# A change to a kernel

A Trainium2 kernel in Tile for eight cores. Each change is traced through the code before it is run; then its result is given, and at the end why.

## The inputs

From the reference program:

~~~python
kernel_name = 'mk_conv_seq_d2_conv_nchw192_914bc8'
~~~

The reference program's inputs, by name, type and shape, before any split over the cores:

~~~text
x: bfloat16 [8, 192, 64, 64]
L0_conv_ln_w: bfloat16 [192]
L0_conv_ln_b: bfloat16 [192]
L0_conv_in_proj_w: bfloat16 [384, 192]
L0_conv_conv_w: bfloat16 [192, 1, 3, 3]
L0_conv_conv_b: bfloat16 [192]
L0_conv_x_proj_w: bfloat16 [4, 20, 192]
L0_conv_dt_proj_w: bfloat16 [4, 192, 12]
L0_conv_dt_proj_b: bfloat16 [4, 192]
L0_conv_A_log: bfloat16 [4, 192, 4]
L0_conv_Ds: bfloat16 [4, 192]
L0_conv_out_norm_w: bfloat16 [192]
L0_conv_out_norm_b: bfloat16 [192]
L0_conv_out_proj_w: bfloat16 [192, 192]
L1_conv_g_w: bfloat16 [96, 192]
L1_conv_g_b: bfloat16 [96]
L1_conv_theta_w: bfloat16 [96, 192]
L1_conv_theta_b: bfloat16 [96]
L1_conv_phi_w: bfloat16 [96, 192]
L1_conv_phi_b: bfloat16 [96]
L1_conv_W_w: bfloat16 [192, 96]
L1_conv_W_b: bfloat16 [192]
~~~

## The kernel

This version passes the check below. Parts that the changes do not touch are left out, as marked.

~~~python
from contextlib import ExitStack
import ml_dtypes
import numpy as np
from concourse import mybir
from concourse.kernels.custom_comms.mesh import tile_mesh_allgather_device
BF = mybir.dt.bfloat16
F32 = mybir.dt.float32
I32 = mybir.dt.int32
AF = mybir.ActivationFunctionType
OP = mybir.AluOpType
AX = mybir.AxisListType
ET = mybir.EngineType
SLOTS = [0, 2, 1, 3]
# ... lines 14 to 16 left out
def _consts():
    c = {}
    c["ident"] = np.eye(128)
    c["ones"] = np.ones((128, 256)) / 192.0
    rep = np.zeros((128, 4, 128))
    for s in range(4):
        for n in range(4):
            for d in range(32):
                rep[32 * s + d, s, 32 * n + d] = 1
    c["rep"] = rep.reshape(128, 512)
    ssum = np.zeros((128, 32))
    for n in range(4):
        for d in range(32):
            ssum[32 * n + d, d] = 1
    c["ssum"] = ssum
    selbc = np.zeros((128, 4, 128))
    for i, (k, r) in enumerate(((0, 12), (0, 16), (2, 12), (2, 16))):
# ... lines 34 to 39 stand in the diff
    c["blk"] = blk
    ua = np.zeros((128, 4, 64))
    for j in range(4):
        for s in range(2):
            for d in range(32):
                ua[32 * j + d, j, 32 * s + d] = 1
    c["ua"] = ua.reshape(128, 256)
    ub = np.zeros((128, 2, 2, 64))
    for h in range(2):
        for j in range(2):
            for s in range(2):
                for d in range(32):
                    ub[64 * h + 32 * j + d, h, j, 32 * s + d] = 1
    c["ub"] = ub.reshape(128, 256)
    return c
def kernel(tc, ins, outs):
    nc = tc.nc
    out = outs[0]
    bf = ml_dtypes.bfloat16
    W = {
        k[3:].replace("conv_", "", 1): v[tuple(slice(None) for _ in v.shape)] for k, v in ins.items() if k != "x"
    }
    xv = ins["x"].rearrange("b c h w -> (b c) (h w)")
    ov = out.rearrange("b c h w -> b c (h w)")
# ... lines 64 to 73 stand in the diff
    C = {}
    o = 0
    for k in cs_:
        C[k] = ctile[:, o : o + cs_[k].shape[1]]
        o += cs_[k].shape[1]
    ident = C["ident"]
    ones = C["ones"].rearrange("p (s m) -> p s m", s=2)
    rep = C["rep"].rearrange("p (k m) -> p k m", k=4)
    selbc = C["selbc"].rearrange("p (k m) -> p k m", k=4)
    ua = C["ua"].rearrange("p (k m) -> p k m", k=4)
    ub = C["ub"].rearrange("p (h j m) -> p h j m", h=2, j=2)
    uA = P.tile([128, 4096], BF, name="uA")
    uB = P.tile([128, 2048], BF, name="uB")
    xdbl = P.tile([128, 4096], BF, name="xdbl")
    zdram = nc.dram_tensor("zscratch", [6, 128, 1024], BF)
    wx = P.tile([128, 2, 128], BF, name="wx")
# ... lines 90 to 93 left out
    wdt = P.tile([128, 6, 4, 32], BF, name="wdt")
    V1 = P.tile([128, 56], F32, name="V1")
    Aneg = P.tile([128, 24], F32, name="Aneg")
    VA = P.tile([128, 2, 8], F32, name="VA")
# ... lines 98 to 107 left out
    dselA = P.tile([128, 128], BF, name="dselA")
    dselB = P.tile([128, 2, 64], BF, name="dselB")
    def full_mm(os_, w, cs, rAs, rB, hs=(0, 1)):
        for o, rA in zip(os_, rAs):
            mm(o, w[:, 0, cs], rA, start=True, stop=False)
        for o, h in zip(os_, hs):
            hr = slice(64 * h, 64 * h + 64)
            mm(o, w[hr, 1, cs], rB[hr, :], start=False, stop=True)
    def halves(p):
        return [p[:, 0:512], p[:, 512:1024]]
    ysball = P.tile([128, 6144], BF, name="ysball")
    ysb = [ysball[:, 1024 * j : 1024 * j + 1024] for j in range(6)]
    xhA = [ysball[:, 2048 + 1024 * i : 3072 + 1024 * i].rearrange("p (h l) -> p h l", h=2) for i in range(4)]
# ... lines 121 to 127 stand in the diff
    QD = top.enter_context(tc.sbuf_pool(name="dt", bufs=2))
# ... lines 129 to 140 stand in the diff
            mm(p[:, 512 * e : 512 * e + 512], selbc[:, 2 * s + w, :], xd(s, 2 * c2 + e), start=True, stop=True)
        copy((Bs, Cs)[w][s][:, 1024 * c2 : 1024 * c2 + 1024], p[:])
    with tc.sbuf_pool(name="pre1", bufs=1) as Q1, tc.sbuf_pool(name="pre", bufs=2) as Q:
        xA, xB, warm = Bs[1], Cs[1][:, 0:2048], Cs[1][:, 2048:2560]
        diag = Cs[2][:, 0:2304].rearrange("p (a t m) -> p a t m", a=2, t=9)
        t_in = [Bs[3][:, 256 * m : 256 * m + 256] for m in range(3)]
        t_q = [Bs[3][:, 768 + 256 * m : 1024 + 256 * m] for m in range(3)]
        winr = Bs[3][:, 1536:2304].rearrange("p (s m) -> p s m", s=2)
        t_w = Bs[3][:, 2304:2496].rearrange("p (s m) -> p s m", s=2)
        t_or = Bs[3][:, 2496:2880].rearrange("p (s m) -> p s m", s=2)
        S3 = Bs[3][0:2, 2880:2976]
        wzrep = Cs[3][:, 0:1536].rearrange("p (s j q d) -> p s j q d", s=2, j=6, q=4)
        wo_t = [Cs[3][:, 1536 + 768 * a : 2304 + 768 * a].rearrange("p (j q d) -> p j q d", j=6, q=4) for a in range(2)]
        wdup = Cs[3][:, 3072:3328].rearrange("p (s m) -> p s m", s=2)
        wo_r = [t.rearrange("p (j c) -> p j c", j=6) for t in (Cs[3][:, 3328:4096], Bs[3][:, 2976:3744])]
# ... lines 156 to 159 left out
        nc.scalar.dma_start(out=ctile[:, 0:384], in_=nc.inline_tensor(call[:, 0:384].copy(), name="cst")[:, :])
        cst = nc.inline_tensor(call[:, 384:].copy(), name="cst2")
# ... lines 162 to 192 left out
        nc.gpsimd.memset(wdt[:], 0.0)
# ... lines 194 to 203 left out
        for r, nm in ((0, "out_norm_w"), (6, "out_norm_b")):
            nc.sync.dma_start(
                out=S1[r : r + 6, :].rearrange("j (q d) -> j q d", q=4),
                in_=W[nm].rearrange("(j d) -> j d", j=6).unsqueeze(1).to_broadcast([6, 4, 32]),
            )
        for s, k in enumerate(SLOTS):
# ... lines 210 to 221 left out
        def tr(o, i):
            n = i.shape[0]
            nc.tensor.transpose(o, i, ident[0:n, 0:n])
        def small():
            return PSY.tile([128, 512], F32, name="sm", tag="y")
        def put(t, rows, dst, col, dup=nc.vector.tensor_copy, evac=nc.vector.tensor_copy):
# ... lines 228 to 231 left out
            evac(
                dst[:, :, col : col + rows], pb[:, 0:256].rearrange("p (s m) -> p s m", s=2)[:, :, 0:rows]
            )
        allm = slice(0, 128)
        fill = []
        mub, cA, cB, sA, sB, rsd = {}, {}, {}, {}, {}, {}
        def M(i):
            p = big()
            full_mm(halves(p), ones, allm, [xAh[:, h, 512 * i : 512 * i + 512] for h in range(2)], xB[:, 512 * i : 512 * i + 512])
            mub[i] = Q.tile([128, 2, 512], BF, name="mub")
            nc.scalar.copy(mub[i][:].rearrange("p h c -> p (h c)"), p[:])
# ... lines 243 to 265 left out
        def I(i):
            pa = big()
            full_mm(halves(pa), win, slice(0, 128), [xhA[i][:, 0, :], xhA[i][:, 1, :]], xhB[i])
            nc.scalar.activation(
# ... lines 270 to 272 left out
                bias=ibias[:, 0:1],
# ... lines 274 to 289 left out
        def vecs(r):
# ... lines 291 to 295 left out
            nc.vector.tensor_copy(VA[:, :, 0:r], VAb[:, :, 0:r])
        def w_in(m, eng=nc.vector):
            if m < 2:
                put(t_in[m], 128, winr, 128 * m)
            else:
                put(t_in[m], 128, winr, 128 * m, nc.gpsimd.tensor_copy, nc.scalar.copy)
            ms = slice(128 * m, 128 * m + 128)
            for s in range(2):
                eng.tensor_scalar(win[:, s, ms], winr[:, s, ms], VA[:, s, 0:1], None, OP.mult)
        def b_in():
# ... lines 306 to 310 left out
            nc.vector.tensor_copy(
                t[:].rearrange("p s (r m) -> p s r m", r=2), winr[:, :, 128:192].unsqueeze(2).to_broadcast([128, 2, 2, 64])
# ... lines 313 to 317 left out
        def w_zrep():
            t = wzrep
            for s in range(2):
                nc.gpsimd.tensor_copy(
                    t[:, s], winr[:, s, 192:384].rearrange("p (j d) -> p j d", j=6).unsqueeze(2).to_broadcast([128, 6, 4, 32])
                )
        def b_z():
            t = wzrep
            p = small()
            for j in range(6):
                mm(p[:, j : j + 1], t[:, 0, j].rearrange("p q d -> p (q d)"), VAb[:, 0, 1:2], start=j == 0, stop=False, skip_group_check=True)
            for j in range(6):
                mm(p[:, j : j + 1], t[0:64, 1, j].rearrange("p q d -> p (q d)"), VAb[0:64, 1, 1:2], start=False, stop=j == 5, skip_group_check=True)
            nc.scalar.copy(zbias[:], p[:, 0:6])
        def taps(a):
            for t9 in range(9):
                nc.gpsimd.tensor_scalar(diag[:, a, t9, :], ident[:], cwf[:, a, t9 : t9 + 1], None, OP.mult)
        def w_x():
            put(t_x, 128, wx, 0, nc.gpsimd.tensor_copy, nc.scalar.copy)
        def w_dt():
# ... lines 338 to 340 left out
            for s, k in enumerate(SLOTS):
                rs = slice(32 * k, 32 * k + 32)
                nc.scalar.copy(wdt[rs, :, s, :], pb[rs, 0:192].rearrange("p (j d) -> p j d", j=6))
        def w_a():
# ... lines 345 to 349 left out
            nc.scalar.copy(V1[:], pb[:, 0:56])
            nc.scalar.activation(Aneg[:], V1[:, 32:56], AF.Exp)
            nc.vector.tensor_scalar(Aneg[:], Aneg[:], -1.0, -1.0e36, OP.mult, OP.max)
        def w_vec():
            pb = small()[:].bitcast(BF)
            tr(pb[0:96, 0:2], S3)
            nc.scalar.copy(V3b[:], pb[0:96, 0:2])
# ... lines 357 to 360 left out
            nc.scalar.copy(wwT[0:96, :], pb[0:96, 0:192])
        def w_q(m):
            put(t_q[m], 96, (wth, wph, wg)[m], 0, nc.gpsimd.tensor_copy, nc.scalar.copy)
        def w_rb():
            for a in range(2):
# ... lines 366 to 371 left out
                nc.scalar.activation(rbias[:, a : a + 1], p[:, 0:1], AF.Identity, bias=VA[:, a, 3:4])
        def w_d():
            nc.vector.reduce_sum(dsum[:], VA[:, :, 4:8], axis=AX.X)
            nc.gpsimd.tensor_scalar(dselA[:], ident[:], dsum[:, 0:1], None, OP.mult)
            nc.gpsimd.tensor_scalar(dselB[:].rearrange("p h c -> p (h c)"), ident[:], dsum[:, 1:2], None, OP.mult)
        def w_copies():
            for a, rows in ((0, 128), (1, 64)):
                nc.gpsimd.tensor_copy(
                    wo_t[a][0:rows],
                    t_or[0:rows, a, :].rearrange("c (j d) -> c j d", j=6).unsqueeze(2).to_broadcast([rows, 6, 4, 32]),
                )
        def w_out(a):
# ... lines 384 to 386 left out
                tr(pb[:, 128 * j : 128 * j + rows], wo_t[a][0:rows, j, :, :].rearrange("c q d -> c (q d)"))
            wo_s = wo_r[a][:, :, 0:rows]
            nc.scalar.copy(wo_s, pb[:, 0:768].rearrange("p (j c) -> p j c", j=6)[:, :, 0:rows])
            for dst, v0 in ((wow, 0), (wob, 6)):
                nc.gpsimd.tensor_tensor(
                    dst[:, :, 128 * a : 128 * a + rows],
                    wo_s,
# ... lines 394 to 399 stand in the diff
            for e in es:
                c = 2 * c2 + e
                for t9 in range(9):
                    dy, dx = divmod(t9, 3)
                    mm(
                        p[:, 512 * e : 512 * e + 512],
                        diag[:, a, t9, :],
                        pad[:, 8 * c + dy : 8 * c + dy + 8, dx : dx + 64],
                        start=t9 == 0,
                        stop=t9 == 8,
                    )
# ... lines 411 to 417 stand in the diff
            for t9 in range(9):
                dy, dx = divmod(t9, 3)
                w, v = cwf[:, a, t9 : t9 + 1], pad[:, r0 + dy : r0 + dy + nr, dx : dx + 64]
                if t9 == 0:
                    eng.tensor_scalar(acc[:], v, w, None, OP.mult)
                else:
# ... lines 424 to 448 stand in the diff
        nc.vector.tensor_copy(warm[0:1, 0:1], p[0:1, 0:1])
        vecs(2)
        M(0)
        w_in(0)
        S(0)
        M(1)
        w_in(1)
# ... lines 456 to 486 left out
        fill += [lambda: w_in(2, nc.gpsimd), w_vec, lambda: (w_zrep(), w_q(0)), lambda: w_q(1), lambda: w_q(2)]
        fill += [lambda: w_out(0), lambda: w_out(1), w_rb, b_z]
        conv(1, 0)
        conv(0, 1)
        silu_ew(0, 40, 8, aA)
        xproj(0)
        conv(0, 2, (0,))
# ... lines 494 to 500 stand in the diff
        conv(0, 3, (0,))
        silu_ew(0, 56, 8, aA2)
        xproj(2)
        xproj(3)
        col_order(2)
        col_order(3)
    with tc.sbuf_pool(name="scan", bufs=2) as Q:
        dts, dtus = {}, {}
        units = []
        for j in range(6):
            for s in range(4):
# ... lines 512 to 526 stand in the diff
            cs = slice(192 + 32 * j, 224 + 32 * j)
            for half in range(2):
                for c in range(2):
                    for q in range(4):
                        i, h = 2 * (q % 2) + c, q // 2
                        o = p[32 * q : 32 * q + 32, 512 * c : 512 * c + 512]
                        hr = slice(64 * h, 64 * h + 64)
                        if half == 0:
# ... lines 535 to 541 stand in the diff
            if c2 == 0:
# ... lines 543 to 629 stand in the diff
            if s == 0 and n == 0:
# ... lines 631 to 670 stand in the diff
                    if j == 5 and c == 1:
                        nc.vector.tensor_copy(o, yp[c][:])
                    else:
                        nc.scalar.copy(o, yp[c][:])
        extra = {u: [] for u in range(-4, NU + 2)}
        for k in range(3):
            extra[9 + 4 * k] += [lambda k=k: (zgate(2 * k), zgate(2 * k + 1))]
        for j in range(1, 6):
            b0 = 8 * (j - 1)
# ... lines 680 to 690 stand in the diff
        th = Bs[3][0:97, :].rearrange("p (i h c) -> p i h c", i=4, h=2)
        ph = uA[0:97, :].rearrange("p (i h c) -> p i h c", i=4, h=2)
        gT = xdbl[:, 0 : 32 * 97].rearrange("p (m o) -> p m o", o=97)
        def A1(h, i):
            return x1A[:, 2048 * h + 512 * i : 2048 * h + 512 * i + 512]
        def B1(i):
            return x1B[:, 512 * i : 512 * i + 512]
        yc = [Cs[0][:, 1024 * j : 1024 * j + 1024] for j in range(4)] + [Bs[1][:, 1024 * j : 1024 * j + 1024] for j in range(2)]
        sq = [Bs[1][:, 2048 + 1024 * j : 3072 + 1024 * j] for j in range(2)] + [
            Cs[1][:, 1024 * j : 1024 * j + 1024] for j in range(4)
        ]
        lv = Bs[2][:, 0:2048].bitcast(F32)
        rs_ = Bs[2][:, 2048:3072]
        mub = Bs[2][:, 3072:4096]
        st = {}
        mus, vars_, pas, pbs = {}, {}, {}, {}
        def reload():
            st["xA"], st["xB"] = dts[4], Bs[0][:, 2048:4096]
            st["zs"] = [dtus[4][:, 1024 * j : 1024 * j + 1024] for j in range(4)]
            st["zs"] += [Bs[0][:, 1024 * j : 1024 * j + 1024] for j in range(2)]
            for j in range(6):
                nc.sync.dma_start(out=st["zs"][j], in_=zdram[j])
            nc.sync.dma_start(out=st["xA"][:], in_=xv[0:128, :])
            for h in range(2):
                nc.sync.dma_start(out=st["xB"][64 * h : 64 * h + 64, :], in_=xv[128:192, 2048 * h : 2048 * h + 2048])
        def shift(i):
            zs = st["zs"]
            c = i % 2
            cs = slice(512 * c, 512 * c + 512)
            hq = [(h, slice(32 * (2 * h + i // 2), 32 * (2 * h + i // 2) + 32)) for h in range(2)]
            xa = st["xA"][:].rearrange("p (h l) -> p h l", h=2)[:, :, 512 * i : 512 * i + 512]
            xb = st["xB"][:, 512 * i : 512 * i + 512]
            p = big()
            for h, qs in hq:
                mm(p[:, 512 * h : 512 * h + 512], ident, xa[:, h, :], start=True, stop=False)
            for j in range(6):
                for h, qs in hq:
                    mm(p[:, 512 * h : 512 * h + 512], wob[qs, j, 0:128], zs[j][qs, cs], start=False, stop=j == 5)
            nc.scalar.copy(xa, p[:].rearrange("p (h l) -> p h l", h=2))
            p = big()
            for h, qs in hq:
                hs = slice(64 * h, 64 * h + 64)
                mm(p[hs, 512 * h : 512 * h + 512], ident[:, hs], xb, start=True, stop=False)
            for j in range(6):
                for h, qs in hq:
                    hs = slice(64 * h, 64 * h + 64)
                    mm(p[hs, 512 * h : 512 * h + 512], wob[qs, j, 128:192], zs[j][qs, cs], start=False, stop=j == 5)
            for h, qs in hq:
                hs = slice(64 * h, 64 * h + 64)
                nc.scalar.copy(xb[hs, :], p[hs, 512 * h : 512 * h + 512])
        def mean(js):
            if js[0] == 0:
                p = big()
                for c in range(2):
                    mus[c] = p[:, 512 * c : 512 * c + 512]
            for c in range(2):
                for j in js:
                    mm(mus[c], C["blk"], ysb[j][:, 512 * c : 512 * c + 512], start=j == 0, stop=j == 5)
            if js[-1] == 5:
                for c in range(2):
                    nc.scalar.copy(mub[:, 512 * c : 512 * c + 512], mus[c])
        def cut(c):
            return slice(512 * c, 512 * c + 512)
        def center(c, act):
            cs = cut(c)
            for j in range(6):
                nc.vector.tensor_tensor(yc[j][:, cs], ysb[j][:, cs], mub[:, cs], OP.subtract)
                if j in act:
                    nc.scalar.activation(sq[j][:, cs], yc[j][:, cs], AF.Square)
                else:
                    nc.vector.tensor_tensor(sq[j][:, cs], yc[j][:, cs], yc[j][:, cs], OP.mult)
        def gate(c, gp):
            for j in range(6):
                eng = nc.gpsimd if j in gp else nc.vector
                eng.tensor_tensor(ysb[j][:, cut(c)], yc[j][:, cut(c)], st["zs"][j][:, cut(c)], OP.mult)
        def var(c):
            cs = cut(c)
            v = PSY.tile([128, 512], F32, name="var", tag="y")
            for j in range(6):
                mm(v[:], C["blk"], sq[j][:, cs], start=j == 0, stop=j == 5)
            nc.scalar.activation(lv[:, cs], v[:], AF.Ln, bias=eps[:])
            nc.scalar.activation(rs_[:, cs], lv[:, cs], AF.Exp, scale=-0.5)
        def scale(c):
            for j in JO:
                nc.vector.tensor_tensor(ysb[j][:, cut(c)], ysb[j][:, cut(c)], rs_[:, cut(c)], OP.mult)
        def tiles(c):
            for i in (c, c + 2):
                for h in range(2):
                    q = 2 * h + i // 2
                    yield i, h, slice(32 * q, 32 * q + 32)
        def startA(c):
            for i in (c, c + 2):
                pas[i] = big()
                for h in range(2):
                    xa = st["xA"][:, 2048 * h + 512 * i : 2048 * h + 512 * i + 512]
                    mm(pas[i][:, 512 * h : 512 * h + 512], ident, xa, start=True, stop=False)
        def startB(c):
            p = big()
            for n, i in enumerate((c, c + 2)):
                pbs[i] = p[:, 512 * n : 512 * n + 512]
                for h in range(2):
                    hs = slice(64 * h, 64 * h + 64)
                    xb = st["xB"][:, 512 * i : 512 * i + 512]
                    mm(pbs[i][hs, :], ident[:, hs], xb, start=True, stop=False, skip_group_check=True)
        def projA(c, w, src, stop):
            for j in JO:
                for i, h, qs in tiles(c):
                    o = pas[i][:, 512 * h : 512 * h + 512]
                    mm(o, w[qs, j, 0:128], src[j][qs, cut(c)], start=False, stop=stop and j == 2)
        def projB(c, w, src, stop):
            for j in JO:
                for i, h, qs in tiles(c):
                    o = pbs[i][64 * h : 64 * h + 64, :]
                    mm(o, w[qs, j, 128:192], src[j][qs, cut(c)], start=False, stop=stop and j == 2, skip_group_check=True)
        JO = (3, 4, 5, 0, 1, 2)
        def residA(c):
            for n, i in enumerate((c, c + 2)):
                o, p = x1Ah[:, :, 512 * i : 512 * i + 512], pas[i][:].rearrange("p (h l) -> p h l", h=2)
                if n == 0:
                    nc.scalar.copy(o, p)
                else:
                    nc.vector.tensor_copy(o, p)
        def residB(c):
            nc.vector.tensor_copy(B1(c), pbs[c])
            nc.scalar.copy(B1(c + 2), pbs[c + 2])
        def heads(i):
            p, p2 = big(), big()
# ... lines 818 to 821 left out
            for w, pp in ((wth, p), (wph, p2)):
                for h in range(2):
                    hr = slice(64 * h, 64 * h + 64)
                    mm(pp[0:96, 512 * h : 512 * h + 512], w[hr, 1, :], B1(i)[hr, :], start=False, stop=True)
            nc.vector.tensor_scalar(th[0:96, i, :, :].rearrange("p h c -> p (h c)"), p[0:96, :], V3[:, 0:1], None, OP.add)
            nc.scalar.copy(ph[0:96, i, :, :].rearrange("p h c -> p (h c)"), p2[0:96, :])
            g = [PSY.tile([128, 512], F32, name="g", tag="y") for h in range(2)]
            for part in range(2):
                for m in range(4):
                    ms = slice(128 * m, 128 * m + 128)
                    for h in range(2):
                        hr = slice(64 * h, 64 * h + 64)
                        o = g[h][:, 96 * m : 96 * m + 96]
                        if part == 0:
                            mm(o, a[h][:, ms], wg[:, 0, :], start=m == 0, stop=False, skip_group_check=True)
                        else:
                            mm(o, B1(i)[hr, ms], wg[hr, 1, :], start=False, stop=m == 3, skip_group_check=True)
            for h in range(2):
                t0 = 8 * i + 4 * h
                o, p = gT[:, t0 : t0 + 4, 0:96], g[h][:, 0:384].rearrange("p (m o) -> p m o", m=4)
                if h:
                    nc.scalar.copy(o, p)
                else:
                    nc.vector.tensor_copy(o, p)
        extra[41] += [reload, lambda: nc.gpsimd.memset(gT[:, :, 96:97], 1.0)]
# ... lines 847 to 890 stand in the diff
        center(0, range(6))
        var(0)
        center(1, (3, 4, 5))
        gate(0, (0, 1, 2))
        startB(0)
        projB(0, wob, st["zs"], False)
        scale(0)
# ... lines 898 to 901 left out
        scale(1)
# ... lines 903 to 913 left out
    with tc.sbuf_pool(name="att2", bufs=2) as Q, tc.sbuf_pool(name="att3", bufs=1) as Q1:
        thf, phf = Bs[3][0:97, :], uA[0:97, :]
# ... lines 916 to 920 left out
        CH = [(256 * c, (0, 1)) for c in range(6)] + [(256 * c, (h,)) for c in (6, 7) for h in range(2)]
        def scores(c, b, kk):
            c0, hs = CH[c]
            w = 256 * len(hs)
            nk = 1024 // w
            p = big()
            for e in range(nk):
                m = key(b * nk + e)
                mm(
                    p[:, w * e : w * e + w],
                    phf[0:kk, 128 * m : 128 * m + 128],
                    th[0:kk, c0 // 512, hs[0] : hs[-1] + 1, c0 % 512 : c0 % 512 + 256],
# ... lines 933 to 935 left out
            e_ = Q.tile([128, 1024], BF, name="e", bufs=4)
            nc.scalar.activation(e_[:], p[:], AF.Exp)
            return e_
        def values(yq, c, b, e_):
            ns = 2 * len(CH[c][1])
            nk, w = 8 // ns, 128 * ns
            for e in range(nk):
                n = b * nk + e
                for s in range(ns):
                    mm(
# ... lines 946 to 950 left out
                        skip_group_check=True,
                    )
        def norm(c, yq):
            c0, hs = CH[c]
            ns = 2 * len(hs)
            yv = yq[:].rearrange("p (s o) -> p s o", s=4)[:, 0:ns, :]
            sm = sums[:, c0 // 64 + 2 * hs[0] :][:, 0:ns]
            nc.vector.tensor_copy(sm.unsqueeze(2), yv[:, :, 96:97])
            rc = Q.tile([128, 4], F32, name="rc")
            nc.vector.reciprocal(rc[:, 0:ns], sm)
            yn = Q.tile([128, 4, 96], BF, name="yn")
            nc.vector.tensor_tensor(
                yn[:, 0:ns, :], yv[:, :, 0:96], rc[:, 0:ns].unsqueeze(2).to_broadcast([128, ns, 96]), OP.mult
            )
            return yn
        def flip(c, yq, yn):
            ns = 2 * len(CH[c][1])
            yb = yq[:].bitcast(BF)
            for s in range(ns):
                nc.tensor.transpose(yb[0:96, 128 * s : 128 * s + 128], yn[:, s, :], ident[:])
            yt = Q.tile([96, 512], BF, name="yt")
            nc.vector.tensor_copy(yt[:, 0 : 128 * ns], yb[0:96, 0 : 128 * ns])
            return yt
        def outA(c, o, yt, mine):
            c0, hs = CH[c]
            w = 256 * len(hs)
            mm(o[:, 0:w], wwT[0:96, 0:128], yt[:, 0:w], start=True, stop=True)
            nc.vector.scalar_tensor_tensor(
# ... lines 979 to 981 left out
                x1Ah[:, hs[0] : hs[-1] + 1, c0 : c0 + 256],
                OP.add,
                OP.add,
            )
        def outB(c, o, yt, mine):
            c0, hs = CH[c]
# ... lines 988 to 990 left out
            rs = slice(64 * hs[0], 64 * hs[-1] + 64)
            nc.vector.scalar_tensor_tensor(
                mine[rs, w : w + 256], o[rs, 0:256], rbias[rs, 1:2], x1B[rs, c0 : c0 + 256], OP.add, OP.add
# ... lines 994 to 996 left out
        def send(c, mine, flagged):
            c0, hs = CH[c]
# ... lines 999 to 1009 left out
            for n, h in enumerate(hs):
                l0 = 2048 * h + c0
# ... lines 1012 to 1019 left out
        def attend(kk, check):
            LAG = 2
            steps = [(c, b) for c, (c0, hs) in enumerate(CH) for b in range(8 * len(hs))]
            es, yqs, st = {}, {}, {}
            todo = {}
            with tc.manual_schedule(engines={ET.PE, ET.Activation}):
                for t in range(len(steps) + LAG + 16):
# ... lines 1027 to 1031 left out
                    if 0 <= v < len(steps):
# ... lines 1033 to 1036 left out
                        if b == 8 * len(CH[c][1]) - 1:
                            late = c >= len(CH) - 2
                            def s1(c=c):
                                st[c] = {"yn": norm(c, yqs[c]), "mine": Q.tile([128, 770], BF, name="mine")}
                            def s2(c=c):
# ... lines 1042 to 1086 left out
~~~

## The check

Each version is built for the chip and then run in the instruction-level simulator with its race detector on. The run must end, and the outputs must be finite and agree with the reference within bounds. A version can fail by a data race, a semaphore race, a deadlock, NaN or inf, wrong values, a read of memory that it has not written, or a refusal by the build. The simulator fills memory that was never written with NaN and refuses most reads of bytes that still belong to an earlier tile. Tile gives a tile its slot at its first write; tiles of one tag take their slots in the order in which the code first writes them, while other ready work may be reordered; a deadlock over slots is found when the kernel is built. The race detector takes semaphore waits and drains, with what follows from them, as order. Queue order serves between TensorE's matmuls and transposes, except in the row-tile case below; on another engine it does not order a compute instruction's write after an earlier compute instruction's read, whatever the distance. It also counts as data races, when nothing orders them, two engines on one PSUM bank and 32-partition quadrant, reads included; two matmuls from different row tiles of one tiling mode into one bank and quadrant; and two Pool instructions in which different Q7 cores both read or both write the same 16 partitions, the cores being counted from each operand's start partition. A wait on an engine's compute instruction covers its earlier compute instructions. Most reads of SBUF or PSUM bytes last written under another tensor's name are refused, padding included.

## Change 1, to the kernel above

~~~diff
--- before.py
+++ after.py
@@ -34,6 +34,11 @@
         for n in range(4):
             selbc[32 * k + r + n, i, 32 * n : 32 * n + 32] = 1
     c["selbc"] = selbc.reshape(128, 512)
+    selcb = np.zeros((128, 128))
+    for i in range(4):
+        for n in range(4):
+            selcb[4 * i + n, 32 * i : 32 * i + 32] = 1
+    c["selcb"] = selcb
     blk = np.zeros((128, 128))
     for q in range(4):
         blk[32 * q : 32 * q + 32, 32 * q : 32 * q + 32] = 1 / 192.0
@@ -64,10 +69,13 @@
     mm = nc.tensor.matmul
     top = ExitStack()
     P = top.enter_context(tc.sbuf_pool(name="pers", bufs=1))
-    PS = top.enter_context(tc.psum_pool(name="psb", bufs=3))
+    PS = top.enter_context(tc.psum_pool(name="psb", bufs=2))
+    PB = top.enter_context(tc.psum_pool(name="pbp", bufs=1))
     PSY = top.enter_context(tc.psum_pool(name="psy", bufs=2))
+    turn = {"n": 0, "of": 3}
     def big():
-        return PS.tile([128, 1024], F32, name="big")
+        turn["n"] += 1
+        return (PB if turn["n"] % turn["of"] == 2 else PS).tile([128, 1024], F32, name="big", tag="big")
     cs_ = _consts()
     call = np.concatenate([cs_[k] for k in cs_], axis=1).astype(bf)
     ctile = P.tile([128, call.shape[1]], BF, name="consts")
@@ -121,7 +129,7 @@
     xhB_ = P.tile([128, 2048], BF, name="xhB")
     xhB = [xhB_[:, 512 * i : 512 * i + 512] for i in range(4)]
     win = P.tile([128, 2, 384], BF, name="win")
-    xdram = nc.dram_tensor("xscratch", [4, 8, 4096], BF)
+    xdram = nc.dram_tensor("xscratch", [2, 4, 4, 4096], BF)
     QB = top.enter_context(tc.sbuf_pool(name="bc", bufs=1))
     Bs = [QB.tile([128, 4096], BF, name=f"B{s}") for s in range(4)]
     Cs = [QB.tile([128, 4096], BF, name=f"C{s}") for s in range(4)]
@@ -129,12 +137,17 @@
     top_manual = ExitStack()
     top_manual.enter_context(tc.manual_schedule(engines={ET.PE, ET.Activation, ET.DVE, ET.Pool, ET.SP}))
     xdV = Bs[2]
-    uAV = uA[:].rearrange("p (h w) -> p w h", h=64)
-    uBV = uB[:].rearrange("p (h w) -> p w h", h=32)
-    def order(flat, vert, s, c):
-        return flat[:, 512 * c : 512 * c + 512] if s < 2 else vert[:, 8 * c : 8 * c + 8, :]
+    def rowv(t):
+        return t.rearrange("p (a h w) -> p h w a", a=2, w=32)
+    def colv(t):
+        return t.rearrange("p (a h b w) -> p b w a h", a=2, b=2, w=32)
+    def order(t, s, c):
+        par, q = (c // 4) ^ (s % 2), c % 4
+        if s < 2:
+            return t[:, 2048 * par + 512 * q : 2048 * par + 512 * q + 512]
+        return colv(t)[:, par, 8 * q : 8 * q + 8]
     def xd(s, c):
-        return order(xdbl, xdbl[:].rearrange("p (h w) -> p w h", h=64), s, c)
+        return order(xdbl[:], s, c)
     def bc_pe(s, w, c2, copy):
         p = big()
         for e in range(2):
@@ -394,6 +407,13 @@
                     V1[:, v0 : v0 + 6].unsqueeze(2).to_broadcast([128, 6, rows]),
                     OP.mult,
                 )
+        def unrow(dst, r0, nr, v, a):
+            nc.scalar.activation(
+                dst[:].rearrange("p (a h w) -> p a h w", a=2, w=32)[:, :, r0 : r0 + nr, :],
+                v.rearrange("p r (w a) -> p a r w", a=2),
+                AF.Silu,
+                bias=VA[:, a, 2:3],
+            )
         def conv(a, c2, es=(0, 1)):
             pad, dst = ((padA, uA), (padB, uB))[a]
             p = big()
@@ -411,7 +431,7 @@
                 if fill:
                     fill.pop(0)()
             n = 512 * len(es)
-            nc.scalar.activation(dst[:, 1024 * c2 : 1024 * c2 + n], p[:, 0:n], AF.Silu, bias=VA[:, a, 2:3])
+            unrow(dst, 16 * c2, 8 * len(es), p[:, 0:n].rearrange("p (r w) -> p r w", w=64), a)
         def conv_ew(eng, a, r0, nr):
             pad = (padA, padB)[a]
             acc = Q1.tile([128, nr, 64], F32, name=f"acc{a}{r0}")
@@ -424,25 +444,26 @@
                     eng.scalar_tensor_tensor(acc[:], v, w, acc[:], OP.mult, OP.add)
             return acc
         def silu_ew(a, r0, nr, acc):
-            dst = (uA, uB)[a]
-            nc.scalar.activation(
-                dst[:, 64 * r0 : 64 * (r0 + nr)], acc[:].rearrange("p r c -> p (r c)"), AF.Silu, bias=VA[:, a, 2:3]
-            )
+            unrow((uA, uB)[a], r0, nr, acc[:], a)
         def xproj(c2):
             p = big()
-            cs = [slice(512 * c, 512 * c + 512) for c in (2 * c2, 2 * c2 + 1)]
             hr = slice(64 * (c2 // 2), 64 * (c2 // 2) + 64)
             for e in range(2):
-                mm(p[:, 512 * e : 512 * e + 512], wx[:, 0, :], uA[:, cs[e]], start=True, stop=False)
+                c0 = 2048 * e + 512 * c2
+                mm(p[:, 512 * e : 512 * e + 512], wx[:, 0, :], uA[:, c0 : c0 + 512], start=True, stop=False)
             for e in range(2):
-                c0 = 1024 * (c2 % 2) + 512 * e
+                c0 = 1024 * e + 512 * (c2 % 2)
                 mm(p[:, 512 * e : 512 * e + 512], wx[hr, 1, :], uB[hr, c0 : c0 + 512], start=False, stop=True)
-            nc.scalar.copy(xdbl[:, 1024 * c2 : 1024 * c2 + 1024], p[:])
+            nc.scalar.copy(
+                xdbl[:].rearrange("p (a l) -> p a l", a=2)[:, :, 512 * c2 : 512 * c2 + 512],
+                p[:].rearrange("p (a l) -> p a l", a=2),
+            )
         def col_order(c2):
-            nc.vector.tensor_copy(
-                xdV[:].rearrange("p (w h) -> p h w", h=64)[:, 16 * c2 : 16 * c2 + 16, :],
-                xdbl[:, 1024 * c2 : 1024 * c2 + 1024].rearrange("p (h w) -> p h w", w=64),
-            )
+            for b in range(2):
+                nc.vector.tensor_copy(
+                    xdV[:].rearrange("p (b w a h) -> p b w a h", b=2, a=2, h=32)[:, b, :, :, 8 * c2 : 8 * c2 + 8],
+                    colv(xdbl[:])[:, b, :, :, 8 * c2 : 8 * c2 + 8],
+                )
         p = big()
         for _ in range(7):
             mm(p[:, 0:512], warm[:, 0:128], warm, start=True, stop=True)
@@ -494,7 +515,7 @@
         silu_ew(1, 16, 16, aB)
         xproj(1)
         for w in range(2):
-            for c2 in range(2):
+            for c2 in (0, 2):
                 bc_pe(0, w, c2, nc.vector.tensor_copy)
         col_order(0)
         col_order(1)
@@ -512,15 +533,19 @@
                 for n, g in enumerate((1, 0) if s % 2 else (0, 1)):
                     units.append((j, s, g, n))
         NU = len(units)
-        def to_dram(ks):
-            for k in ks:
-                src = xdbl if k % 2 == 0 else xdV
-                nc.sync.dma_start(out=xdram[k], in_=src[32 * k + 12 : 32 * k + 20, :])
+        def to_dram(ss):
+            for s in ss:
+                k = SLOTS[s]
+                src = (xdbl if s < 2 else xdV)[32 * k + 12 : 32 * k + 20, :]
+                for f in range(2):
+                    a = f ^ (s % 2)
+                    nc.sync.dma_start(
+                        out=xdram[:, s, :, 2048 * f : 2048 * f + 2048], in_=src[:, 2048 * a : 2048 * a + 2048]
+                    )
         def bc(s, w):
             for n in range(4):
-                r = 4 * w + n
                 nc.sync.dma_start(
-                    out=(Bs, Cs)[w][s][32 * n : 32 * n + 32, :], in_=xdram[SLOTS[s], r : r + 1, :].to_broadcast([32, 4096])
+                    out=(Bs, Cs)[w][s][32 * n : 32 * n + 32, :], in_=xdram[w, s, n : n + 1, :].to_broadcast([32, 4096])
                 )
         def zgate(j):
             p = big()
@@ -535,7 +560,7 @@
                             mm(o, win[:, 0, cs], xhA[i][:, h, :], start=True, stop=False)
                         else:
                             mm(o, win[hr, 1, cs], xhB[i][hr, :], start=False, stop=True)
-            z = Q.tile([128, 1024], BF, name="z", bufs=2)
+            z = Q.tile([128, 1024], BF, name="z", bufs=1)
             nc.scalar.activation(z[:], p[:], AF.Silu, bias=zbias[:, j : j + 1])
             nc.sync.dma_start(out=zdram[j], in_=z[:])
         def soft(j, c2):
@@ -543,87 +568,138 @@
                 dts[j] = QD.tile([128, 4096], BF, name="dt")
             p = big()
             for e in range(2):
-                c = 2 * c2 + e
-                es = slice(512 * e, 512 * e + 512)
-                mm(p[0:64, es], wdt[:, j, 0:2, :].rearrange("p s d -> p (s d)"), xd(0, c), start=True, stop=True)
-                mm(p[64:128, es], wdt[:, j, 2:4, :].rearrange("p s d -> p (s d)"), xd(2, c), start=True, stop=True)
+                for s in range(4):
+                    o = p[32 * s : 32 * s + 32, 512 * e : 512 * e + 512]
+                    mm(o, wdt[:, j, s, :], xd(s, 2 * c2 + e), start=True, stop=True)
             nc.scalar.activation(
                 dts[j][:, 1024 * c2 : 1024 * c2 + 1024], p[:], AF.Softplus, bias=V1[:, 12 + j : 13 + j]
             )
+        def u_order(j, c2):
+            p = big()
+            for e in range(2):
+                c = 2 * c2 + e
+                q = c % 4
+                for s in range(4):
+                    o = p[32 * s : 32 * s + 32, 512 * e : 512 * e + 512]
+                    par = (c // 4) ^ (s % 2)
+                    if j < 4:
+                        mm(o, ua[:, j, 0:32], order(uA[:], s, c), start=True, stop=True)
+                    elif s < 2:
+                        c0 = 1024 * par + 512 * (q % 2)
+                        mm(o, ub[:, q // 2, j - 4, 0:32], uB[:, c0 : c0 + 512], start=True, stop=True)
+                    else:
+                        pv = o.rearrange("p (w a h) -> p w a h", a=2, h=32)
+                        for hh in range(2):
+                            mm(
+                                pv[:, :, :, 16 * hh : 16 * hh + 16],
+                                ub[:, hh, j - 4, 0:32],
+                                colv(uB[:])[:, par, 8 * q : 8 * q + 8],
+                                start=hh == 0,
+                                stop=hh == 1,
+                                skip_group_check=True,
+                            )
+            return p
         def u4(j, c2):
             if c2 == 0:
                 dtus[j] = QD.tile([128, 4096], BF, name="dtu")
-            p = big()
-            for e in range(2):
-                c = 2 * c2 + e
-                es = slice(512 * e, 512 * e + 512)
-                if j < 4:
-                    mm(p[0:64, es], ua[:, j, :], order(uA, uAV, 0, c), start=True, stop=True)
-                    mm(p[64:128, es], ua[:, j, :], order(uA, uAV, 2, c), start=True, stop=True)
-                else:
-                    mm(p[0:64, es], ub[:, c // 4, j - 4, :], uB[:, 512 * (c % 4) : 512 * (c % 4) + 512], start=True, stop=True)
-                    pv = p[64:128, es].rearrange("p (w h) -> p w h", w=8)
-                    for hh in range(2):
-                        mm(
-                            pv[:, :, 32 * hh : 32 * hh + 32],
-                            ub[:, hh, j - 4, :],
-                            uBV[:, 8 * c : 8 * c + 8, :],
-                            start=hh == 0,
-                            stop=hh == 1,
-                            skip_group_check=True,
-                        )
-            nc.scalar.copy(dtus[j][:, 1024 * c2 : 1024 * c2 + 1024], p[:])
+            nc.scalar.copy(dtus[j][:, 1024 * c2 : 1024 * c2 + 1024], u_order(j, c2)[:])
         def dtu0(c2):
             if c2 == 0:
                 dtus[0] = QD.tile([128, 4096], BF, name="dtu")
-            p = big()
-            for e in range(2):
-                c = 2 * c2 + e
-                es = slice(512 * e, 512 * e + 512)
-                mm(p[0:64, es], ua[:, 0, :], order(uA, uAV, 0, c), start=True, stop=True)
-                mm(p[64:128, es], ua[:, 0, :], order(uA, uAV, 2, c), start=True, stop=True)
             cs = slice(1024 * c2, 1024 * c2 + 1024)
-            nc.vector.tensor_tensor(dtus[0][:, cs], p[:], dts[0][:, cs], OP.mult)
+            nc.vector.tensor_tensor(dtus[0][:, cs], u_order(0, c2)[:], dts[0][:, cs], OP.mult)
         def dtu(j, c2):
             cs = slice(1024 * c2, 1024 * c2 + 1024)
             nc.vector.tensor_tensor(dtus[j][:, cs], dtus[j][:, cs], dts[j][:, cs], OP.mult)
-        bt, at, ht, hct, yps = {}, {}, {}, {}, {}
+        bt, dr, at, mt, bp, ht, cbd, yps = {}, {}, {}, {}, {}, {}, {}, {}
         def load(u):
             j, s, g, n = units[u]
-            bt[u] = Q.tile([128, 2048], BF, name="b", bufs=5)
-            src = dtus[j][32 * s : 32 * s + 32, 2048 * g : 2048 * g + 2048]
-            for m in range(4):
-                q = nc.gpsimd if u < 2 and m > 1 else nc.sync
-                q.dma_start(out=bt[u][32 * m : 32 * m + 32, :], in_=src)
+            bt[u] = Q.tile([128, 2, 1024], BF, name="b", bufs=5)
+            dr[u] = Q.tile([128, 2, 1024], BF, name="d", bufs=4)
+            for t, src in ((dr[u], dts[j]), (bt[u], dtus[j])):
+                src = src[32 * s : 32 * s + 32, :].rearrange("p (f l) -> p f l", f=2)[:, :, 1024 * g : 1024 * g + 1024]
+                for m in range(4):
+                    q = nc.gpsimd if u < 2 and m > 1 else nc.sync
+                    q.dma_start(out=t[32 * m : 32 * m + 32, :, :], in_=src)
+        def decay1(u):
+            j, s, g, n = units[u]
+            col = 6 * SLOTS[s] + j
+            nc.scalar.activation(dr[u][:], dr[u][:], AF.Exp, scale=Aneg[:, col : col + 1])
         def decay(u):
             j, s, g, n = units[u]
-            at[u] = Q.tile([128, 2048], F32, name="a", bufs=3)
+            col = 6 * SLOTS[s] + j
+            at[u] = Q.tile([128, 1024], F32, name="a", bufs=2)
+            p = big()
+            for f in range(2):
+                for e in range(2):
+                    l0 = 2048 * f + 1024 * g + 512 * e
+                    mm(p[:, 512 * e : 512 * e + 512], rep[:, s, :], dts[j][:, l0 : l0 + 512], start=f == 0, stop=f == 1)
+            nc.scalar.activation(at[u][:], p[:], AF.Exp, scale=Aneg[:, col : col + 1])
+        def half(t, g):
+            return t[:].rearrange("p (f l) -> p f l", f=2)[:, :, 1024 * g : 1024 * g + 1024]
+        def bmul(u, eng=nc.gpsimd):
+            j, s, g, n = units[u]
+            eng.tensor_tensor(bt[u][:], bt[u][:], half(Bs[s], g), OP.mult)
+        def carry(u):
+            mt[u] = Q.tile([128, 1024], BF, name="m", bufs=1)
+            nc.vector.tensor_tensor(mt[u][:], dr[u][:, 1, :], bt[u][:, 0, :], OP.mult)
+        def pairsum(u):
+            bp[u] = PB.tile([128, 1024], F32, name="bp", tag="big")
+            for r, st_, sp in ((bt[u][:, 1, :], True, False), (mt[u][:], False, True)):
+                for e in range(2):
+                    es = slice(512 * e, 512 * e + 512)
+                    mm(bp[u][:, es], ident, r[:, es], start=st_, stop=sp)
+        def scan(u):
+            j, s, g, n = units[u]
+            rev = s % 2 == 1
+            ht[u] = Q.tile([128, 1026], BF, name="h", bufs=2)
+            st = slice(None, None, -1) if rev else slice(None)
+            o, edge = (ht[u][:, 0:1024], ht[u][:, 1024:1025]) if rev else (ht[u][:, 2:1026], ht[u][:, 1:2])
+            if n == 0:
+                init = 0.0
+                nc.vector.memset(edge, 0.0)
+            else:
+                init = ht[u - 1][:, 0:1] if rev else ht[u - 1][:, 1025:1026]
+                nc.vector.tensor_copy(edge, init)
+            nc.vector.tensor_tensor_scan(o[:, st], at[u][:, st], bp[u][:, st], init, OP.mult, OP.add)
+        def cfold(u, eng):
+            j, s, g, n = units[u]
+            eng.tensor_tensor(dr[u][:, 0, :], dr[u][:, 0, :], half(Cs[s], g)[:, 0, :], OP.mult)
+        def cmul(u):
+            j, s, g, n = units[u]
+            h0, hp = (0, 1) if s % 2 == 1 else (2, 1)
+            nc.vector.tensor_tensor(bt[u][:, 1, :], ht[u][:, h0 : h0 + 1024], half(Cs[s], g)[:, 1, :], OP.mult)
+            nc.vector.tensor_tensor(bt[u][:, 0, :], ht[u][:, hp : hp + 1024], dr[u][:, 0, :], OP.mult)
+        CB = Q.tile([128, 2048], BF, name="CB", bufs=1)
+        cst_ = {}
+        def cb_load():
+            for w in range(2):
+                cst_[w] = (Q.tile([128, 2048], BF, name="cbd", bufs=1) if w else CB)[0:16, :]
+                nc.sync.dma_start(out=cst_[w], in_=xdram[w, :, :, 0:2048].rearrange("s n l -> (s n) l"))
+        def cb_make():
+            nc.vector.tensor_tensor(cst_[1], cst_[0], cst_[1], OP.mult)
             for c2 in range(2):
                 p = big()
                 for e in range(2):
-                    l0 = 2048 * g + 1024 * c2 + 512 * e
-                    mm(p[:, 512 * e : 512 * e + 512], rep[:, s, :], dts[j][:, l0 : l0 + 512], start=True, stop=True)
-                col = 6 * SLOTS[s] + j
-                nc.scalar.activation(
-                    at[u][:, 1024 * c2 : 1024 * c2 + 1024], p[:], AF.Exp, scale=Aneg[:, col : col + 1]
-                )
-        def bmul(u, eng=nc.gpsimd):
-            j, s, g, n = units[u]
-            eng.tensor_tensor(bt[u][:], bt[u][:], Bs[s][:, 2048 * g : 2048 * g + 2048], OP.mult)
-        def scan(u):
-            j, s, g, n = units[u]
-            rev = s % 2 == 1
-            ht[u] = Q.tile([128, 2048], BF, name="h", bufs=3)
-            st = slice(None, None, -1) if rev else slice(None)
-            if n == 0:
-                init = 0.0
-            else:
-                init = ht[u - 1][:, 0:1] if rev else ht[u - 1][:, 2047:2048]
-            nc.vector.tensor_tensor_scan(ht[u][:, st], at[u][:, st], bt[u][:, st], init, OP.mult, OP.add)
-        def cmul(u):
-            j, s, g, n = units[u]
-            eng = nc.gpsimd if u % 3 == 1 and u > 6 else nc.vector
-            eng.tensor_tensor(bt[u][:], ht[u][:], Cs[s][:, 2048 * g : 2048 * g + 2048], OP.mult)
+                    l0 = 1024 * c2 + 512 * e
+                    mm(p[:, 512 * e : 512 * e + 512], C["selcb"][0:16, :], cst_[1][:, l0 : l0 + 512], start=True, stop=True)
+                nc.scalar.copy(CB[:, 1024 * c2 : 1024 * c2 + 1024], p[:])
+        def cb_mul(j):
+            cbd[j] = Q.tile([128, 2048], BF, name="cbd", bufs=1)
+            nc.vector.tensor_tensor(cbd[j][:], CB[:], dtus[j][:, 0:2048], OP.mult)
+        def cb_sum(j, s):
+            w = ident[32 * s : 32 * s + 32, 32 * s : 32 * s + 32]
+            t = cbd[j][32 * s : 32 * s + 32, :]
+            for c in range(2):
+                for q in range(4):
+                    o = yps[j][c][32 * q : 32 * q + 32, :]
+                    r0 = 16 * q + 8 * c
+                    if s < 2:
+                        o, r = o.rearrange("p (l a) -> p a l", a=2)[:, s % 2, :], t[:, 32 * r0 : 32 * r0 + 256]
+                    else:
+                        o = o.rearrange("p (h a w) -> p a h w", a=2, w=64)[:, s % 2]
+                        r = t.rearrange("p (w h) -> p h w", h=32)[:, r0 // 2 : r0 // 2 + 4, :]
+                    mm(o, w, r, start=False, stop=False, skip_group_check=True)
         def ysum(u):
             j, s, g, n = units[u]
             hc = bt[u]
@@ -631,40 +707,45 @@
                 yps[j] = [PSY.tile([128, 512], F32, name=f"yp{c}", tag="y") for c in range(2)]
                 for c in range(2):
                     for q in range(4):
-                        l0 = 1024 * q + 512 * c
+                        r0 = 16 * q + 8 * c
                         if j < 4:
-                            w, r = dselA[:, 32 * j : 32 * j + 32], uA[:, l0 : l0 + 512]
+                            w, r = dselA[:, 32 * j : 32 * j + 32], rowv(uA[:])[:, r0 : r0 + 8]
                         else:
                             w = dselB[:, q // 2, 32 * (j - 4) : 32 * (j - 4) + 32]
-                            r = uB[:, l0 % 2048 : l0 % 2048 + 512]
+                            r = rowv(uB[:])[:, r0 % 32 : r0 % 32 + 8]
                         mm(yps[j][c][32 * q : 32 * q + 32, :], w, r, start=True, stop=False, skip_group_check=True)
             yp = yps[j]
             last = s == 3 and n == 1
+            hx = hc[:, ::-1, :] if s % 2 else hc[:]
             if s < 2:
+                hv = hx.rearrange("p a (h w) -> p h w a", w=32)
                 for c in range(2):
                     for qq in range(2):
                         q = 2 * g + qq
                         mm(
                             yp[c][32 * q : 32 * q + 32, :],
                             C["ssum"],
-                            hc[:, 1024 * qq + 512 * c : 1024 * qq + 512 * c + 512],
+                            hv[:, 16 * qq + 8 * c : 16 * qq + 8 * c + 8],
                             start=False,
                             stop=False,
                             skip_group_check=True,
                         )
             else:
-                hv = hc[:].rearrange("p (w h) -> p h w", w=32)
+                hv = hx.rearrange("p a (w h) -> p h a w", h=32)
                 for c in range(2):
                     for q in range(4):
-                        o = yp[c][32 * q : 32 * q + 32, :].rearrange("p (r w) -> p r w", r=8)
+                        o = yp[c][32 * q : 32 * q + 32, :].rearrange("p (h a w) -> p h a w", a=2, w=64)
                         mm(
-                            o[:, :, 32 * g : 32 * g + 32],
+                            o[:, :, :, 32 * g : 32 * g + 32],
                             C["ssum"],
-                            hv[:, 16 * q + 8 * c : 16 * q + 8 * c + 8, :],
+                            hv[:, 8 * q + 4 * c : 8 * q + 4 * c + 4],
                             start=False,
                             stop=last,
                             skip_group_check=True,
                         )
+            if s == 3 and n == 0:
+                for s2 in range(4):
+                    cb_sum(j, s2)
             if last:
                 for c in range(2):
                     o = ysb[j][:, 512 * c : 512 * c + 512]
@@ -680,11 +761,14 @@
             extra[b0 + 1] += [lambda j=j: (u4(j, 0), u4(j, 1))]
             extra[b0 + 2] += [lambda j=j: (u4(j, 2), u4(j, 3))]
             extra[b0 + 3] += [lambda j=j: [soft(j, c) for c in range(4)]]
-            extra[b0 + 5] += [lambda j=j: (dtu(j, 0), dtu(j, 1))]
-            extra[b0 + 6] += [lambda j=j: (dtu(j, 2), dtu(j, 3))]
-        extra[0] += [lambda: [bc_pe(0, 1, c2, ac) for c2 in (2, 3)]]
+            extra[b0 + 5] += [lambda j=j: (dtu(j, 0), dtu(j, 2))]
+            extra[b0 + 6] += [lambda j=j: (dtu(j, 1), dtu(j, 3))]
+            extra[8 * j] += [lambda j=j: cb_mul(j)]
+        extra[4] += [cb_make]
+        extra[5] += [lambda: cb_mul(0)]
+        extra[0] += [lambda: [bc_pe(0, 1, c2, ac) for c2 in (1, 3)]]
         extra[0] += [lambda: bc(2, 1)]
-        extra[1] += [lambda: bc(3, 0)]
+        extra[1] += [lambda: bc(3, 0), cb_load]
         extra[2] += [lambda: bc(3, 1)]
         x1A, x1B = Cs[2], uB
         x1Ah = x1A[:].rearrange("p (h l) -> p h l", h=2)
@@ -847,44 +931,62 @@
         extra[44] += [lambda: nc.scalar.preload_act_table_set("natural_log_exp_and_others")]
         late = {43: [1], 44: [3]}
         dv, ac = nc.vector.tensor_copy, nc.scalar.copy
-        for c2 in range(4):
+        turn["of"] = 99999
+        turn["n"] = 3
+        for c2 in (0, 2, 1, 3):
             soft(0, c2)
             dtu0(c2)
-            if c2 % 2 == 1:
-                load(c2 // 2)
-            if c2 == 1:
-                to_dram((2, 1, 3))
+            if c2 > 1:
+                load(c2 - 2)
+            if c2 == 2:
+                to_dram((2, 1, 3, 0))
         load(2)
         bc(1, 1)
         bc(2, 0)
+        decay1(0)
         decay(0)
         bmul(0, nc.vector)
-        bc_pe(0, 0, 2, ac)
+        carry(0)
+        pairsum(0)
+        cfold(0, nc.vector)
+        bc_pe(0, 0, 1, ac)
         bc_pe(0, 0, 3, ac)
-        decay(1)
-        for c2 in (2, 3, 0, 1):
+        decay1(1)
+        for c2 in (1, 3, 0, 2):
             bc_pe(1, 0, c2, ac)
         while fill:
             fill.pop(0)()
+        bmul(1, nc.vector)
         for u in range(NU):
+            if u >= 1:
+                ysum(u - 1)
             for f in extra[u]:
                 f()
             if u + 3 < NU:
                 load(u + 3)
+            if u + 1 < NU:
+                decay(u + 1)
             if u + 2 < NU:
-                decay(u + 2)
+                decay1(u + 2)
                 bmul(u + 2)
+            if u + 1 < NU:
+                gp = u % 2 == 1 and u > 4
+                if gp:
+                    cfold(u + 1, nc.gpsimd)
+                carry(u + 1)
             scan(u)
-            if u == 0:
-                bmul(1, nc.vector)
+            if u + 1 < NU:
+                pairsum(u + 1)
             cmul(u)
-            if u >= 1:
-                ysum(u - 1)
+            if u + 1 < NU and not gp:
+                cfold(u + 1, nc.vector)
             for i in late.get(u, ()):
                 shift(i)
             if u == 46:
                 mean(range(5))
         ysum(NU - 1)
+        turn["of"] = 3
+        turn["n"] = 0
         mean([5])
         startA(0)
         projA(0, wob, st["zs"], False)
~~~

### Trace

1. The diff, in order.
 - `selcb` joins the constants: 128 more bf16 columns in `ctile`.
 - PSUM: `psb` goes 3→2, a new pool `pbp` has bufs 1, and `turn` chooses the pool in `big()`.
 - `xdram` becomes `[2, 4, 4, 4096]`. `rowv`, `colv`, `order`, `unrow`, `xproj` and `col_order` put `uA`, `uB`, `xdbl` and `xdV` into parity-split layouts.
 - `to_dram`, `bc`, `soft` and `u4` use that order, and `u_order` is new. Tile `z` goes to bufs 1.
 - The scan becomes a pairwise scan: new tags `d`, `m`, `CB`, `cbd`, a PSUM tile `bp` on `pbp`, and smaller `a` and `h`.
 - New functions `cb_load`, `cb_make`, `cb_mul` and `cb_sum`; `ysum` calls `cb_sum`, and the main loop is reordered.

2. PSUM space. `[128, 1024]` F32 is 4096 bytes, so two banks. `psb` 2×2, `pbp` 1×2 and `psy` 2×1 make 8 banks, which is the whole of PSUM.

3. Does `big()` ever take the `pbp` slot while `bp` is live? Before the loop `turn["of"] = 99999` and `turn["n"] = 3`, so `n % of == 2` cannot occur in a few hundred calls. `bp[u+1]` is written by `pairsum(u + 1)` after `scan(u)`, the last reader of `bp[u]`. One slot suffices. `mean(range(5))` at u=46 holds one `psb` slot, and u=47 needs no `decay`. No slot cycle there.

4. SBUF of the scan pool, bytes per partition. Before: b 20480, a 24576, h 12288, z 4096, sum 61440. After: b 20480, d 16384, a 8192, m 2048, h 2×2052=4104, CB 4096, cbd 4096, z 2048, sum 61448. With 256 for `selcb`, growth is about 264 bytes plus any padding of `h`. The rest of the budget is not printed, so no total can be formed; growth is small.

5. Layout. `unrow` stores column 2w+a at `(a h w)`. `colv` splits row 2h+b, giving parity b and pair index (2w+a)·32+h, which is the column scan order. `order` flips the parity for odd s, so the first half f=0 is always the earlier element of a pair in scan direction. `xproj(2)` reads `uA` columns 2048e+1024..+512, rows 32..47 of parity e, and `uB` partitions 64..127 at 1024e. Consistent.

6. Early broadcast: `for c2 in (0, 2)` reads `xdbl` columns 0..1023 and 2048..3071. `xproj(0)` and `xproj(1)` have written exactly those. Written before read. What the left-out lines 156 to 159 place in the new destination columns is not visible.

7. `to_dram` sends `src[:, ...]` of shape `[8, 2048]` to `xdram[:, s, :, ...]` of shape `[2, 4, 2048]`. Element counts and order agree (w, then n). Whether the builder demands equal shapes is not shown; the Trainium skill does not say. The SBUF side steps partitions only in dim 0, which is the legal form. This remains a small build risk.

8. Recurrence. `decay` sums the two dt values in PSUM (`start=f == 0, stop=f == 1`) and applies Exp, giving a1·a0. `carry` gives a1·b0, and `pairsum` adds b1. `scan` forward writes `ht[:, 2:1026]` with the edge at column 1, and `cmul` reads the previous state at 1..1024. Reverse writes 0..1023 with the edge at 1024 and reads 1..1024. The missing term C0·b0 is `CB * dtus[j][:, 0:2048]`. The algebra closes. The scan takes one PSUM input (`bp`) and one SBUF input, within the one-PSUM-input limit for VectorE.

9. Lifetimes. `load(8j)` runs at trip 8j−3, after that trip's `dtu(j, 0), dtu(j, 2)`, and g=0 needs columns 0..1023 and 2048..3071. `load(8j+1)` follows chunks 1 and 3. `cb_mul(j)` at trip 8j precedes `u4(j+2, 0)` at 8j+9, and `cbd[j]`'s last read at trip 8j+7 precedes `cb_mul(j+1)` at 8j+8. `cst_[1]` is read in `cb_make` at trip 4 before `cbd[0]` at trip 5. No slot deadlock is visible.

10. `u_order` for j≥4, s≥2: two matmuls with K=128 write disjoint columns of one bank and quadrant. The first clears the bits and the second overwrites where they are clear. Both use all rows, so queue order serves.

11. `cb_sum`: `w = ident[32 * s : 32 * s + 32, 32 * s : 32 * s + 32]` and `t = cbd[j][32 * s : 32 * s + 32, :]`. K=32 and M=32, so the row tile is set by the operands' start partition 32s and the column tile by the output's 32q. Do different s meet in one bank and quadrant? First trip, j=0, emitted at trip 7 by `ysum(6)`: s2=0, c=0, q=0 writes `yps[0][0][0:32]` from row tile 0. Seven more matmuls from row tile 0 follow, over the other (c, q). Then s2=1, c=0, q=0 writes `yps[0][0][0:32]` from row tile 32. s2=2 and s2=3 write the same place from 64 and 96.

12. Is there a wait between them? `for s2 in range(4): cb_sum(j, s2)` issues 32 matmuls back to back on TensorE. `cbd[j]` was made by one VectorE instruction, so one wait serves all of them. No other engine reads `yps` until `last`. Queue order is not enough across row tiles: the Trainium skill's PSUM page says that different row tiles may not access one bank at the same time and that software must synchronise them. Tile leaves such a pair to queue order. The even and odd columns of s=0 and s=1 do not help, since the conflict goes by bank and quadrant.

13. Do the other small-K matmuls share this? `zgate` ties h to q//2, one 64-row tile per quadrant. `shift` gives each h its own bank, and `projA` gives each (i, h) its own bank. `projB` puts h in separate quadrants. Each bank and quadrant receives a single small row tile there. `cb_sum` is the place where four row tiles converge on one quadrant.

14. Weighing. The arithmetic, PSUM count and lifetimes hold as far as printed. The certain fault is `cb_sum`: row tiles 0, 32, 64 and 96 write each bank and quadrant of `yps[j]` with no wait, on every schedule, first at j=0. The DMA shape in step 7 and the unseen space total could stop the build earlier but are only possible. The forecast is a data race, a PSUM conflict between row tiles.

Verdict before the run: it fails with a data race (chance of passing: 8 in 100).

### Result

The version failed with a data race.

~~~text
concourse.bass_interp.WorkerRaceCondition: Worker process crashed during simulation: 1 (exit code 1), 2 (exit code 1), 3 (exit code 1), 4 (exit code 1), 5 (exit code 1), 6 (exit code 1), 7 (exit code 1), 8 (exit code 1)
Worker 1 raised bass_rust.PsumBankConflict: PSUM bank conflict (core 0): PE WRITE(yp0_931) and the earlier PE WRITE(yp0_931) both use PSUM bank 7, partitions 0-31, and nothing orders them: the earlier instruction is PE instruction #974 and engine PE is only synchronized with PE instructions through #924. PSUM collision: two Tensor Engine matmuls from different row tiles (stationary operands at SBUF partitions 0 and 32, tiling mode 32x32) write the same PSUM bank quadrant (partitions 0-31 and 0-31) without ordering. The PE array runs different row tiles of one tiling mode concurrently; on trn2  [cut]
Prior Instruction I-1281 :  PE Matmult out=[dt.float32@yp0_931_set:[[512, 32], [2, 256]]] in=[dt.bfloat16@cbd_1197_set:[[2048, 32], [1, 256]], dt.bfloat16@consts_106_set:[[2208, 32], [1, 32]]] start_tensor_calc=False stop_tensor_calc=False tile_size=(32, 32) tile_position=(0, 0) ldweights=False  layer=timed_kernel
Current Instruction I-1289 :  PE Matmult out=[dt.float32@yp0_931_set+1:[[512, 32], [2, 256]]] in=[dt.bfloat16@cbd_1197_set+65536:[[2048, 32], [1, 256]], dt.bfloat16@consts_106_set+70688:[[2208, 32], [1, 32]]] start_tensor_calc=False stop_tensor_calc=False tile_size=(32, 32) tile_position=(32, 0) ldweights=False  layer=timed_kernel
Prior Instruction Traceback:
File "kernel.py", line 962, in kernel
ysum(u - 1)
File "kernel.py", line 748, in ysum
cb_sum(j, s2)
File "kernel.py", line 702, in cb_sum
mm(o, w, r, start=False, stop=False, skip_group_check=True)
~~~

## Trying a fix

Step 11 found it, and step 12 the missing wait. The message's I-1281 and I-1289 are its s2=0 and s2=1 writes of `yp0_931`: `tile_position` (0, 0) against (32, 0), bank 7, partitions 0-31. The text is cut after "on trn2". A repair must read all four directions from one row tile.

~~~diff
--- before.py
+++ after.py
@@ -689,6 +689,6 @@
             nc.vector.tensor_tensor(cbd[j][:], CB[:], dtus[j][:, 0:2048], OP.mult)
         def cb_sum(j, s):
-            w = ident[32 * s : 32 * s + 32, 32 * s : 32 * s + 32]
-            t = cbd[j][32 * s : 32 * s + 32, :]
+            w = ident[:, 32 * s : 32 * s + 32]
+            t = cbd[j][:]
             for c in range(2):
                 for q in range(4):
~~~

Column block s of `ident` over all 128 rows picks the same 32 rows of `cbd[j]`; the other rows meet zeros. `cb_mul` writes every partition with finite values, so no NaN enters. All matmuls into `yps[j]` then span the full rows, and queue order serves. No tile or matmul is added. The risk is a second fault that the first one hid, after trip 7 or in the tail where `turn` changes, or values outside the bounds. Chance of passing: 77 in 100.

The patched version passed the check.

The run confirms that with the full-row operands the whole check passes, values and the tail after trip 7 included; the patched version was not run on a chip. The patch cures the fault: no order is added, and the change keeps its pairwise scan and its count of matmuls. "A repair must read all four directions from one row tile" is too strong: a wait between the row tiles would also supply the order.

## Why change 1 failed

By the Trainium skill's PSUM page, different row tiles may not access one bank at the same time, and software must order them. Before the change every matmul into `yps[j]` (`dselA`, `dselB`, `C["ssum"]`) contracted all 128 rows, so queue order served.

A chip could be harmed too: that page records error 1004 at four or more fp32 columns per matmul. Whether two writes eight matmuls apart overlap there is not shown.

The trace in hindsight. Steps 11 and 12 decided it, and both hold. Recounted: the 8 PSUM banks, the scan pool's 61440 and 61448 bytes, and the 32 matmuls of `cb_sum` hold as well.

The first result already settled step 7's doubt about the `xdram` shapes and step 4's about space, since the program was built and simulated. The patched version keeps both unchanged, and its pass bears out the layout and the algebra of steps 5 and 8.

Steps 4 and 6 leaned on left-out lines and said so.

To carry over. When a change adds matmuls that slice the contraction to fewer than 128 partitions, list the start partition of each stationary operand against the PSUM bank and quadrant written; two different row tiles of one tiling mode in one need an order that queue order does not give.
